# A change to a kernel

A Trainium2 kernel in raw Bass. Each change is traced through the code before it is run; then its result is given, and at the end why.

## The inputs

From the reference program:

~~~python
kernel_name = 'mk_seq_preln_d1_jaxref_r8_f6f91c'
~~~

The reference program's inputs, by name, type and shape:

~~~text
L0_attn_x: float32 [16, 256, 128]
L0_attn_Wd_q_w: float32 [128, 64]
L0_attn_Wd_q_b: float32 [64]
L0_attn_Wu_q_w: float32 [64, 128]
L0_attn_Wu_q_b: float32 [128]
L0_attn_Wq_r_w: float32 [64, 128]
L0_attn_Wq_r_b: float32 [128]
L0_attn_Wk_r_w: float32 [128, 128]
L0_attn_Wk_r_b: float32 [128]
L0_attn_Wd_kv_w: float32 [128, 64]
L0_attn_Wd_kv_b: float32 [64]
L0_attn_Wu_k_w: float32 [64, 128]
L0_attn_Wu_k_b: float32 [128]
L0_attn_Wu_v_w: float32 [64, 128]
L0_attn_Wu_v_b: float32 [128]
L0_attn_Wo_w: float32 [128, 128]
L0_attn_Wo_b: float32 [128]
L0_ffn_gate_w: float32 [128, 24]
L0_ffn_gate_b: float32 [24]
L0_ffn_w1: float32 [24, 128, 512]
L0_ffn_b1: float32 [24, 512]
L0_ffn_w2: float32 [24, 512, 128]
L0_ffn_b2: float32 [24, 128]
~~~

## The kernel

This version passes the check below. Parts that the changes do not touch are left out, as marked.

~~~python
from contextlib import ExitStack
import numpy as np
import concourse.bass as bass
from concourse import mybir
F32 = mybir.dt.float32
BF16 = mybir.dt.bfloat16
U32 = mybir.dt.uint32
I32 = mybir.dt.int32
ALU = mybir.AluOpType
ACT = mybir.ActivationFunctionType
AX = mybir.AxisListType
P = 128
NB, S, D = 16, 256, 128
H, HD = 16, 8
DQ = 64
NE, DF, TOPK = 24, 512, 2
FC = DF // P
QT = S // P
T = NB * S
NT = T // P
# ... lines 21 to 27 stand in the diff
REG = T + P
ROWW = D + 4
TILES = (TOPK * T + NE * (P - 1)) // P
UNROLL, SLOTS = 8, 8
TILES = -(-TILES // UNROLL) * UNROLL
# ... lines 33 to 45 left out
W_KR = W_U + 5 * P
W_O = W_KR + 2 * P
# ... lines 48 to 60 stand in the diff
    c[:, C_ID:C_ID + P] = np.eye(P)
# ... lines 62 to 81 left out
def build(nc, x_in, w_in, r_in, b2_in, w1_in, w2_in, c_in, rows_in, out):
    with ExitStack() as ctx:
        def sb(name, shape, dt=F32):
            return ctx.enter_context(nc.sbuf_tensor(name, shape, dt))
        def ps(name, shape):
            return ctx.enter_context(nc.psum_tensor(name, shape, F32))
# ... lines 88 to 93 stand in the diff
        consts = sb("consts", [P, NCONST])
        wts = sb("wts", [P, NW])
        brow = sb("brow", [P, NR])
        w1 = sb("w1", [P, NE, DF + D])
        w2 = sb("w2", [P, NE, FC, D])
        rows = sb("rows", [P, NT, TOPK], U32)
        top_all = sb("top_all", [P, NT, TOPK])
# ... lines 101 to 112 stand in the diff
        turn1 = sb("turn1", [P, 2 * S])
        turn2 = sb("turn2", [P, 2 * S])
        qk = sb("qk", [P, 2 * S])
        rest = sb("rest", [P, 2 * S])
# ... lines 117 to 123 stand in the diff
        mrow = [sb(f"mrow{i}", [NP * NG, S], BF16) for i in range(2)]
        pr = [sb(f"pr{i}", [P, NG, QT, S]) for i in range(2)]
        sums = sb("sums", [P, S])
        outT = sb("outT", [P, S])
# ... lines 128 to 131 left out
        st2 = sb("st2", [P, QT, 6])
# ... lines 133 to 138 stand in the diff
        top8 = sb("top8", [P, QT, 8])
# ... lines 140 to 155 left out
        gates = sb("gates", [P, NT, TOPK])
        gtmp = sb("gtmp", [P, 2, NT])
# ... lines 158 to 165 stand in the diff
        s2 = [ps(f"s2_{i}", [P, QT, S]) for i in range(2)]
        pv = ps("pv", [P, 2, S])
        pa = ps("pa", [P, 512])
        pm = ps("pm", [P, 512])
        pb = ps("pb", [P, 512])
        tps = [pa, pb]
# ... lines 172 to 181 stand in the diff
        SPREAD = 16 * (NP + 1)
        HALF = H // 2
        ld_x0, ld_id, ld_c, ld_w, ld_x, ld_r, ld_w1, ld_b2, ld_w2 = (sem(n) for n in (
            "ld_x0", "ld_id", "ld_c", "ld_w", "ld_x", "ld_r", "ld_w1", "ld_b2", "ld_w2"))
        set_v, set_p, bias_st = sem("set_v"), sem("set_p"), sem("bias_st")
# ... lines 187 to 194 stand in the diff
        spread_in = [sem(f"spread_in{i}") for i in range(2)]
        s2_full, exp_done, pv_full, norm_st = sem("s2_full"), sem("exp_done"), sem("pv_full"), sem("norm_st")
        ln1_st, rstd1_st, xn_done, xb_done = sem("ln1_st"), sem("rstd1_st"), sem("xn_done"), sem("xb_done")
        xT_full, xT_done, ct_full, ct_done = sem("xT_full"), sem("xT_done"), sem("ct_full"), sem("ct_done")
        r1_full, r1_done, r2_full, r2_done = sem("r1_full"), sem("r1_done"), sem("r2_full"), sem("r2_done")
# ... lines 200 to 206 stand in the diff
        plan_st, table_full, table_done, pads_out, ends_done = sem("plan_st"), sem("table_full"), sem("table_done"), sem("pads_out"), sem("ends_done")
        gate_st, gexp_done = sem("gate_st"), sem("gexp_done")
# ... lines 209 to 215 left out
        def wait(eng, s, value):
            if isinstance(value, int) and value <= 0:
                return
            eng.wait_ge(s, value)
        def known_count(eng, value):
            return value if isinstance(value, int) else eng.compute_val(value)
        def wait_apart(eng, s, value):
            if isinstance(value, int):
                wait(eng, s, value)
                return
            value = known_count(eng, value)
            eng.wait_ge(ld_c, 16)
            eng.wait_ge(s, value)
# ... lines 229 to 256 left out
        class Held:
            def __init__(self, b):
                known = isinstance(b, int)
# ... lines 260 to 268 stand in the diff
            with eng.Fori(0, (last - first) // 4) as i:
# ... lines 270 to 275 left out
        def _(sp):
# ... lines 277 to 287 left out
            def store_parts(m):
                done, read = known_count(sp, m + 1), known_count(sp, m * SPREAD)
                wait(sp, part3_done, done)
                for half in range(2):
                    wait(sp, spread_in[half], read)
                sp.dma_start(parts_out.rearrange("z i (p s) -> p (z i) s", s=S),
                             qkp[:, :, :, :].rearrange("p z i s -> p (z i) s")).then_inc(stored_parts, 16)
            def spread_rows(m, s, half):
# ... lines 296 to 305 left out
                for i in range(NP):
                    sp.dma_start(qrows[s][w * i:w * (i + 1), hs, :],
                                 q.rearrange("i (d f) -> d i f", d=HD)[:, :, fs]).then_inc(spread_in[half], 16)
            def add_maxima(m, s, j):
# ... lines 310 to 345 stand in the diff
                    sp.dma_start(w2[:, e:e + 4, :, :], w2v[:, e:e + 4, :, :]).then_inc(ld_w2, 16)
            sp.wait_ge(s2_full, NB * H)
# ... lines 348 to 373 left out
        def _(pe):
            def pass1(m, s, h):
                if h % HALF == 0:
                    wait(pe, spread_in[h // HALF], (m + 1) * SPREAD)
                wait(pe, max_done, m * H + (h - 1))
                for t in range(QT):
                    mm = nc.tensor.matmul(s1[h % 2][:, t, :], qrows[s][0:KR, h, t * P:(t + 1) * P],
                                          krows[s][0:KR, h, :], start=True, stop=True)
                mm.then_inc(s1_full, 1)
            def turn_max(m, s, j):
                wait(pe, split_done, m * NQ + (j + 1))
                wait(pe, mt_done, m * NQ + j)
                for t in range(QT):
                    mm = nc.tensor.matmul(mturn[:, t * P:(t + 1) * P], mxp[j % 2][:, t, :, :].rearrange("p i g -> p (i g)"),
                                          ident16[:, :], start=True, stop=True)
                mm.then_inc(mt_full, 1)
            def pass2(b, s, h):
                if h % NG == 0:
                    wait(pe, max_in[h // NG], (b + 1) * 16)
                wait(pe, exp_done, b * H + (h - 1))
                for t in range(QT):
# ... lines 395 to 413 stand in the diff
                for t in range(QT):
                    mm = nc.tensor.transpose(pb[:, t * P:(t + 1) * P], xn[:, t, :], ident)
# ... lines 416 to 450 left out
            def rank(b):
# ... lines 452 to 457 left out
                nc.tensor.matmul(pa[:, w:w + NE], one16[:, :], chosen[:, 1, :], start=False, stop=True,
                                 skip_group_check=True).then_inc(rank_full, 1)
            def step(b, s):
# ... lines 461 to 482 stand in the diff
                            rotary(b + 2, 1, r2_full, pb)
                        elif (q, g) == (0, 3):
# ... lines 485 to 505 left out
            for m in range(2):
# ... lines 507 to 512 left out
                rotary(m, 1, r2_full, lead_banks[1])
# ... lines 514 to 519 stand in the diff
            pe.wait_ge(r1_done, 2)
            rotary(2, 0, r1_full, pb)
            pe.wait_ge(set_v, 7)
# ... lines 523 to 531 stand in the diff
            pe.wait_ge(rank_done, NB + 1)
# ... lines 533 to 566 left out
        def _(act):
# ... lines 568 to 573 left out
            def take_maxima(m, j):
                wait(act, mt_full, m * NQ + (j + 1))
                if j < 2:
                    wait(act, max_in[j + 2], m * 16)
                else:
                    wait(act, max_in[j - 2], (m + 1) * 16)
                nc.scalar.copy(mrow[j % 2][:, :], mturn).then_inc(mt_done, 1)
# ... lines 581 to 590 left out
            def take_ct(b):
                wait(act, ct_full, b + 1)
# ... lines 593 to 612 stand in the diff
            def step(b, s):
# ... lines 614 to 656 stand in the diff
            nc.scalar.activation(gtmp[:, 1, :], gtmp[:, 0, :], ACT.Exp).then_inc(gexp_done, 1)
# ... lines 658 to 680 left out
        def _(dve):
# ... lines 682 to 706 stand in the diff
                dve.wait_ge(ln1_st, first + last)
                for t in range(first, last):
                    nc.vector.bn_aggr(mv1[:, t, :], st1[:, t, :]).then_inc(ln1_st, 1)
            def normalise_x(b):
                dve.wait_ge(rstd1_st, 2 if b < 2 else 4)
                wait(dve, xT_full, b)
                for t in range(QT):
                    last = nc.vector.tensor_scalar(xn[:, t, :], x_all[:, bass.ds(b * QT + t, 1), :].rearrange("p o d -> p (o d)"),
                                                   mv1[:, bass.ds(b * QT + t, 1), 0:1].rearrange("p o d -> p (o d)"),
                                                   rstd1[:, bass.ds(b * QT + t, 1)], ALU.subtract, ALU.mult)
                last.then_inc(xn_done, 1)
# ... lines 718 to 723 left out
            def take_qk(b, bank):
                wait(dve, qk_full, b + 1)
# ... lines 726 to 749 stand in the diff
                wait(dve, wo_full, b + 1)
# ... lines 751 to 814 left out
            def step(b, s):
                held = Held(b)
                for h in range(H):
                    q, g = divmod(h, NG)
# ... lines 819 to 836 stand in the diff
                        elif (q, g) == (0, 1):
# ... lines 838 to 852 left out
# ... lines 853 to 874 stand in the diff
                        elif (q, g) == (1, 1) and not straight:
                            choose_rows(b - 2, s)
                        elif (q, g) == (1, 2) and not straight:
# ... lines 878 to 889 stand in the diff
                        elif (q, g) == (3, 3) and isinstance(b, int) and b == NB:
                            dve.wait_ge(x2T_full, NB)
# ... lines 892 to 897 left out
            nc.vector.memset(vm[0][:, :, :, :], 0.0).then_inc(set_v, 1)
            nc.vector.memset(pay[:, :, :, D:ROWW], 0.0).then_inc(set_v, 1)
# ... lines 900 to 906 stand in the diff
            nc.vector.tensor_copy(tri16[:, :], consts[:, C_TRI:C_TRI + P]).then_inc(set_v, 1)
# ... lines 908 to 914 stand in the diff
                nc.vector.tensor_scalar(biasqk[:, i, :], consts[:, C_COS:C_COS + S], wts[:, c + 1:c + 2], wts[:, c:c + 1],
                                        ALU.mult, ALU.add).then_inc(bias_st, 1)
            dve.wait_ge(bias_st, 2)
            for i in range(2):
# ... lines 919 to 947 stand in the diff
            link(nc.vector.tensor_tensor(count[:, 0, :], after, consts[:, C_BASE:C_BASE + NE], ALU.subtract))
# ... lines 949 to 1012 left out
        def _(pool):
            def deviation(mv, ve, rstd, done, before):
# ... lines 1015 to 1017 left out
                nc.gpsimd.tensor_tensor(rstd, ve, powers[:, 0, 0:n], ALU.pow).then_inc(done, 1)
# ... lines 1019 to 1027 stand in the diff
                nc.gpsimd.tensor_tensor(xs, xs, brow[:, None, R_O:R_O + D].broadcast_to([P, QT, D]), ALU.add).then_inc(xb_done, 1)
# ... lines 1029 to 1036 left out
            def third_part(b):
# ... lines 1038 to 1078 stand in the diff
                        nc.gpsimd.indirect_dma_start(
                            dispatched, bass.IndirectOffsetOnAxis(ap=pos[:, n:n + 1], axis=0),
                            pay[:, t, k, :], None).then_inc(sent, 16)
            def step(b, s):
# ... lines 1083 to 1131 stand in the diff
                t = Tile(turn, k, -1)
# ... lines 1133 to 1143 left out
def kernel(**inputs):
# ... lines 1145 to 1148 left out
    def turned(w):
        return w.reshape(*w.shape[:-1], D // 2, 2)[..., ::-1].reshape(w.shape)
    def col(v):
        return v.reshape(-1, 1)
# ... lines 1153 to 1167 stand in the diff
              "constants": shape_constants(), "rows": result_rows()}
# ... lines 1169 to 1176 left out
~~~

## The check

Each version is built for the chip and then run in the instruction-level simulator with its race detector on. The run must end, and the outputs must be finite and agree with the reference within bounds. A version can fail by a data race, a semaphore race, a deadlock, NaN or inf, wrong values, a read of memory that it has not written, or a refusal by the build. The simulator fills memory that was never written with NaN and refuses most reads of bytes that still belong to an earlier tile.

## Change 1, to the kernel above

~~~diff
--- before.py
+++ after.py
@@ -21,7 +21,7 @@
 NG = 4
 NQ = H // NG
 NP = 3
-QW = NG * HD
+VW = 32
 KR = NP * NP * HD
 SCALE = float(H + 2 * DQ) ** -0.5
 EPS = 1e-5
@@ -48,13 +48,13 @@
 W_G = W_O + P
 W_B1 = W_G + NE
 W_B = W_B1 + NE * FC
-NW = W_B + 7
-R_V, R_O, R_G = 0, P, 2 * P
+NW = W_B + 8
+R_O, R_G = 0, P
 NR = R_G + NE
 def by_dimension():
     return np.arange(D).reshape(H, HD).T.reshape(-1)
-def by_half():
-    return np.arange(D).reshape(H // 8, NG, 2, HD).transpose(0, 2, 1, 3).reshape(-1)
+def by_tile():
+    return np.arange(D).reshape(2, 2, NG, HD).transpose(0, 2, 1, 3).reshape(-1)
 def shape_constants():
     c = np.zeros((P, NCONST), np.float32)
     p = np.arange(P)
@@ -88,6 +88,7 @@
         def sem(name):
             return ctx.enter_context(nc.semaphore(name))
         dispatched = nc.dram_tensor("dispatched", ((NE + 1) * REG, ROWW), F32, kind="Internal").ap()
+        weighed_out = nc.dram_tensor("weighed_out", (2, P, S), F32, kind="Internal").ap()
         parts_out = nc.dram_tensor("parts_out", (2, NP, D * S), BF16, kind="Internal").ap()
         results = nc.dram_tensor("results", (TOPK * T, D), F32, kind="Internal").ap()
         x_all = sb("x_all", [P, NT, D])
@@ -101,12 +102,13 @@
         tri16 = sb("tri16", [P, P], BF16)
         one16 = sb("one16", [P, P], BF16)
         ident16 = sb("ident16", [P, P], BF16)
-        powers = sb("powers", [P, 2, NT])
+        powers = sb("powers", [P, 3, NT])
         biasqk = sb("biasqk", [P, 2, S])
         st1 = sb("st1", [P, NT, 6])
         mv1 = sb("mv1", [P, NT, 2])
         ve1 = sb("ve1", [P, NT])
         rstd1 = sb("rstd1", [P, NT])
+        shift1 = sb("shift1", [P, NT])
         xn = sb("xn", [P, QT, D])
         xnT = sb("xnT", [P, S])
         ct = sb("ct", [P, S])
@@ -117,7 +119,7 @@
         weighed_sb = sb("weighed_sb", [P, 2, S])
         qkp = sb("qkp", [P, 2, NP, S], BF16)
         vst = sb("vst", [P, QT, D])
-        vm = [sb(f"vm{i}", [P, QT, NQ, NG * 2 * QW]) for i in range(2)]
+        vm = [sb(f"vm{i}", [P, QT, H, VW]) for i in range(2)]
         mx = [sb(f"mx{i}", [P, QT, NG]) for i in range(2)]
         mrest = sb("mrest", [P, QT, NG])
         mxp = [sb(f"mxp{i}", [P, QT, NP, NG], BF16) for i in range(2)]
@@ -133,6 +135,7 @@
         mv2 = sb("mv2", [P, QT, 2])
         ve2 = sb("ve2", [P, QT])
         rstd2 = sb("rstd2", [P, QT])
+        shift2 = sb("shift2", [P, QT])
         pay = sb("pay", [P, QT, TOPK, ROWW])
         xn2T = sb("xn2T", [P, S])
         sc = sb("sc", [P, QT, NE])
@@ -158,8 +161,8 @@
         tin = [sb(f"tin{i}", [P, ROWW]) for i in range(SLOTS)]
         ridx = [sb(f"ridx{i}", [P, 1], U32) for i in range(SLOTS)]
         tT = [turn1[:, 0:P], turn2[:, 0:P]]
-        w1s = [vm[i // 2][:, :, :, :].rearrange("p t j f -> p (t j f)")[:, i % 2 * (DF + D):(i % 2 + 1) * (DF + D)]
-               for i in range(4)]
+        w1s = [vm[i][:, :, :, :].rearrange("p t h f -> p (t h f)")[:, 0:DF + D] for i in range(2)]
+        w1s += [sb(f"w1s{i}", [P, DF + D])[:, :] for i in range(2)]
         hT = [pr[i][:, :, 0, 0:P] for i in range(2)]
         yo = [pr[i // NG][:, i % NG, 1, 0:D] for i in range(SLOTS)]
         s1 = [ps(f"s1_{i}", [P, QT, S]) for i in range(2)]
@@ -172,10 +175,10 @@
         hps = s2
         yps = s1
         lead_banks = [pa, *(bank[:, :, :].rearrange("p t s -> p (t s)") for bank in s2)]
-        def own_columns(i, first):
+        def own_columns(i, first, n):
             v = vm[i][:, :, :, :]
             return bass.AP(tensor=v.tensor, offset=v.offset + first,
-                           ap=[v.ap[0], [NG * 2 * QW, QT * NQ], [2 * QW + HD, NG], [1, HD]])
+                           ap=[v.ap[0], [2 * VW, QT * H // 2], [VW + VW // 2, 2], [1, n]])
         ident = consts[:, C_ID:C_ID + P]
         mturn = pm[0:NP * NG, 0:S]
         IN_USE = 2 * H * S // DF
@@ -187,8 +190,10 @@
         id_done = sem("id_done")
         pad_st = sem("pad_st")
         s1_full, max_done, split_st, split_done = sem("s1_full"), sem("max_done"), sem("split_st"), sem("split_done")
+        weighed_st, nums_in, sums_in, shift_st = sem("weighed_st"), sem("nums_in"), sem("sums_in"), sem("shift_st")
+        obias_full, obias_st = sem("obias_full"), sem("obias_st")
         mt_full, mt_done = sem("mt_full"), sem("mt_done")
-        sums_done, nums_done, inv_st, pv_done = sem("sums_done"), sem("nums_done"), sem("inv_st"), sem("pv_done")
+        inv_st, pv_done = sem("inv_st"), sem("pv_done")
         max_in = [sem(f"max_in{j}") for j in range(NQ)]
         part1_done, rest_done, part2_done, part3_done = sem("part1_done"), sem("rest_done"), sem("part2_done"), sem("part3_done")
         stored_parts, neg_st = sem("stored_parts"), sem("neg_st")
@@ -200,7 +205,7 @@
         turn_st, qk_full, qk_done = sem("turn_st"), sem("qk_full"), sem("qk_done")
         v_full, vst_done, v_done = sem("v_full"), sem("vst_done"), sem("v_done")
         wo_full, x2_done, ln2_st, rstd2_st, xn2_done = sem("wo_full"), sem("x2_done"), sem("ln2_st"), sem("rstd2_st"), sem("xn2_done")
-        centred, twin_done, xc_done = sem("centred"), sem("twin_done"), sem("xc_done")
+        shift1_st = sem("shift1_st")
         x2T_full, x2T_done, gate_full, sc_done = sem("x2T_full"), sem("x2T_done"), sem("gate_full"), sem("sc_done")
         top_st, chosen_done, rank_full, rank_done = sem("top_st"), sem("chosen_done"), sem("rank_full"), sem("rank_done")
         pos_st, idx_done, sent = sem("pos_st"), sem("idx_done"), sem("sent")
@@ -260,9 +265,13 @@
                 self.attend, self.lead, self.project, self.prepare = (not known or b + i < NB for i in range(4))
                 self.route, self.send = (not known or 0 <= b - i < NB for i in (1, 2))
         def leading(b, s, q):
+            return (b, s, q + 3) if q < 1 else (b + 1, 1 - s, q - 1)
+        def turning(b, s, q):
             return (b, s, q + 2) if q < 2 else (b + 1, 1 - s, q - 2)
-        def turning(b, s, q):
-            return (b, s, q + 1) if q < NQ - 1 else (b + 1, 1 - s, 0)
+        def leads(held, q):
+            return held.attend if q < 1 else held.lead
+        def turns(held, q):
+            return held.attend if q < 2 else held.lead
         SP_PADS = NE // 2
         def pad(eng, first, last):
             eng.wait_ge(ends_done, 1)
@@ -310,36 +319,61 @@
                 turned = known_count(sp, m * NQ + (j + 1))
                 wait(sp, mt_done, turned)
                 sp.dma_start(qrows[s][KR:KR + NP, NG * j:NG * j + NG, :], mrow[j % 2][:, :]).then_inc(max_in[j], 16)
+            def store_weighed(b):
+                done, read = known_count(sp, b + 1), known_count(sp, b * 16)
+                wait(sp, pv_done, done)
+                wait(sp, nums_in, read)
+                wait(sp, sums_in, read)
+                sp.dma_start(weighed_out.rearrange("r p s -> p r s"), weighed_sb[:, :, :]).then_inc(weighed_st, 16)
+            def load_weighed(b):
+                stores, used = known_count(sp, (b + 1) * 16), known_count(sp, b)
+                wait(sp, weighed_st, stores)
+                wait(sp, norm_st, used)
+                rows_out = weighed_out.rearrange("r (c i x) s -> (r c i) (x s)", c=NG, i=2)
+                sp.dma_start(sums[:, :], rows_out[:, None, 0:S].broadcast_to([H, HD, S])).then_inc(sums_in, 16)
+                wait(sp, wo_full, used)
+                sp.dma_start(outT[:, :], rows_out[:, S:(HD + 1) * S]).then_inc(nums_in, 16)
             def step(b, s):
                 held = Held(b)
-                for q in range(NQ):
-                    if held.lead if q == NQ - 1 else held.attend:
-                        add_maxima(*turning(b, s, q))
-                    if q == 0 and held.lead and not (isinstance(b, int) and b == 0):
-                        spread_rows(b + 1, 1 - s, 1)
-                    if q == 1 and held.project and not (isinstance(b, int) and b < 2):
-                        e = (b - 2) * (NE // (NB - 4))
-                        sp.dma_start(w1[:, bass.ds(e, NE // (NB - 4)), 0:DF], w1v[:, bass.ds(e, NE // (NB - 4)), :]).then_inc(ld_w1, 16)
-                    if q == 1 and isinstance(b, int) and b < 2:
-                        e = slice(b * NE // 2, (b + 1) * NE // 2)
-                        sp.dma_start(w1[:, e, DF:DF + D], b2_in.partition_broadcast(P).rearrange("p (e d) -> p e d", e=NE)[:, e, :]
-                                     ).then_inc(ld_b2, 16)
-                    if q == 1 and isinstance(b, int) and NB - 4 <= b < NB:
-                        n = (NE - IN_USE) // 4
-                        e = IN_USE + n * (b - (NB - 4))
-                        sp.dma_start(w2[:, e:e + n, :, :], w2v[:, e:e + n, :, :]).then_inc(ld_w2, 16)
-                    if q == 2 and held.project:
-                        store_parts(b + 2)
+                known = isinstance(b, int)
+                if held.lead and not (known and b == 0):
+                    spread_rows(b + 1, 1 - s, 1)
+                if held.route:
+                    store_weighed(b - 1)
+                if held.attend:
+                    add_maxima(*turning(b, s, 0))
+                if held.route:
+                    load_weighed(b - 1)
+                if held.attend:
+                    add_maxima(*turning(b, s, 1))
+                if held.project and not (known and b < 2):
+                    e = (b - 2) * (NE // (NB - 4))
+                    sp.dma_start(w1[:, bass.ds(e, NE // (NB - 4)), 0:DF], w1v[:, bass.ds(e, NE // (NB - 4)), :]).then_inc(ld_w1, 16)
+                if known and b < 2:
+                    e = slice(b * NE // 2, (b + 1) * NE // 2)
+                    sp.dma_start(w1[:, e, DF:DF + D], b2_in.partition_broadcast(P).rearrange("p (e d) -> p e d", e=NE)[:, e, :]
+                                 ).then_inc(ld_b2, 16)
+                if known and NB - 4 <= b < NB:
+                    n = (NE - IN_USE) // 4
+                    e = IN_USE + n * (b - (NB - 4))
+                    sp.dma_start(w2[:, e:e + n, :, :], w2v[:, e:e + n, :, :]).then_inc(ld_w2, 16)
+                if held.project:
+                    store_parts(b + 2)
+                if held.lead:
+                    add_maxima(*turning(b, s, 2))
                 if held.project:
                     spread_rows(b + 2, s, 0)
+                if held.lead:
+                    add_maxima(*turning(b, s, 3))
             sp.wait_ge(neg_st, 2)
             store_parts(0)
             for half in range(2):
                 spread_rows(0, 0, half)
             store_parts(1)
             add_maxima(0, 0, 0)
-            for half in range(2):
-                spread_rows(1, 1, half)
+            spread_rows(1, 1, 0)
+            add_maxima(0, 0, 1)
+            spread_rows(1, 1, 1)
             pipeline(sp, step)
             def second_weights(first, last):
                 for e in range(first, last, 4):
@@ -395,19 +429,20 @@
                     mm = nc.tensor.matmul(s2[h % 2][:, t, :], krows[s][0:KR + NP, h, t * P:(t + 1) * P],
                                           qrows[s][0:KR + NP, h, :], start=True, stop=True)
                 mm.then_inc(s2_full, 1)
-            def weigh(b, s, h):
-                r, i = divmod(h // 2, NG)
-                if h == 0:
+            def weigh(b, s, j, t):
+                r, i = divmod(j, 2)
+                if j == 0 and t == 0:
                     wait(pe, v_done, b + 1)
                     wait(pe, pv_done, b)
-                wait(pe, exp_done, b * H + (h + 2))
-                for t in range(QT):
-                    for c in range(2):
-                        mm = nc.tensor.matmul(pv[2 * QW * c:2 * QW * (c + 1), r, :],
-                                              vm[s][:, t, 2 * r + c, 2 * QW * i:2 * QW * (i + 1)],
-                                              pr[h // NG % 2][:, h % NG + c, t, :],
-                                              start=(i == 0 and t == 0), stop=(i == NG - 1 and t == QT - 1), skip_group_check=True)
+                wait(pe, exp_done, b * H + NG * (j + 1))
+                for c in range(NG):
+                    mm = nc.tensor.matmul(pv[VW * c:VW * (c + 1), r, :], vm[s][:, t, (r * NG + c) * 2 + i, :],
+                                          pr[j % 2][:, c, t, :],
+                                          start=(i == 0 and t == 0), stop=(i == 1 and t == QT - 1), skip_group_check=True)
                 mm.then_inc(pv_full, 2)
+            def out_bias():
+                pe.wait_ge(vst_done, 2)
+                nc.tensor.matmul(pb[:, 0:D], sums[:, 0:D], wts[:, W_O:W_O + P], start=True, stop=True).then_inc(obias_full, 1)
             def x_turned(b):
                 wait(pe, xn_done, b + 1)
                 wait(pe, vst_done, b)
@@ -461,22 +496,22 @@
                 held = Held(b)
                 for h in range(H):
                     q, g = divmod(h, NG)
-                    if held.attend if q < 2 else held.lead:
+                    if leads(held, q):
                         m, ms, j = leading(b, s, q)
                         pass1(m, ms, NG * j + g)
                     if held.attend:
                         pass2(b, s, h)
-                    if g == 1 and (held.lead if q == NQ - 1 else held.attend):
+                    if g == 1 and turns(held, q):
                         turn_max(*turning(b, s, q))
                     if held.send and (q, g) == (1, 1):
                         rank(b - 2)
                     if held.prepare and (q, g) == (2, 1):
                         x_turned(b + 3)
-                    if g % 2 == 1:
-                        if q == 0 and held.route:
-                            weigh(b - 1, 1 - s, H - NG + g - 1)
-                        elif q > 0 and held.attend:
-                            weigh(b, s, h - NG - 1)
+                    if q == 0 and g == 1 and held.route:
+                        for t in range(QT):
+                            weigh(b - 1, 1 - s, NQ - 1, t)
+                    if q > 0 and g % 2 == 1 and held.attend:
+                        weigh(b, s, q - 1, g // 2)
                     if held.project:
                         if (q, g) == (0, 0):
                             wait(pe, r1_done, b + 3)
@@ -514,6 +549,9 @@
                 wait(pe, qk_done, m)
                 plain(m, lead_banks[2])
                 values(m)
+            pe.wait_ge(bias_st, 5)
+            out_bias()
+            pe.wait_ge(obias_st, 1)
             x_turned(2)
             compress(2)
             pe.wait_ge(ct_done, 3)
@@ -523,9 +561,10 @@
             pe.wait_ge(id_done, 1)
             for h in range(NG):
                 pass1(0, 0, h)
-            turn_max(0, 0, 0)
-            for h in range(NG, 2 * NG):
-                pass1(0, 0, h)
+            for j in range(2):
+                for g in range(NG):
+                    pass1(0, 0, NG * (j + 1) + g)
+                turn_max(0, 0, j)
             pe.wait_ge(qk_done, 2)
             pipeline(pe, step)
             pe.wait_ge(plan_st, PLAN)
@@ -593,20 +632,28 @@
                 nc.scalar.activation(ct[:, :], pb[:, 0:S], ACT.Identity, bias=wts[:, W_B:W_B + 1]).then_inc(ct_done, 1)
             def take_weighted(b):
                 wait(act, pv_full, (b + 1) * H)
+                wait(act, weighed_st, b * 16)
                 nc.scalar.copy(weighed_sb[:, :, :], pv[:, :, :]).then_inc(pv_done, 1)
-            def spread_sums(b):
-                wait(act, pv_done, b + 1)
-                wait(act, norm_st, b)
-                for j in range(NQ):
-                    r = QW * (2 * (j % 2) + 1)
-                    last = nc.scalar.copy(sums[QW * j:QW * (j + 1), :], weighed_sb[r:r + QW, j // 2, :])
-                last.then_inc(sums_done, 1)
-            def spread_weighted(b):
-                wait(act, wo_full, b)
-                for j in range(NQ):
-                    r = 2 * QW * (j % 2)
-                    last = nc.scalar.copy(outT[QW * j:QW * (j + 1), :], weighed_sb[r:r + QW, j // 2, :])
-                last.then_inc(nums_done, 1)
+            def take_values(b):
+                wait(act, v_full, b + 1)
+                wait(act, v_done, b)
+                nc.scalar.copy(vst[:, :, :], pb[:, 0:S].rearrange("p (t d) -> p t d", t=QT)).then_inc(vst_done, 1)
+            def normalise_x(b):
+                if isinstance(b, int) and b < 5:
+                    act.wait_ge(shift1_st, 6)
+                wait_apart(act, xT_full, b)
+                for t in range(QT):
+                    last = nc.scalar.activation(xn[:, t, :], x_all[:, bass.ds(b * QT + t, 1), :].rearrange("p o d -> p (o d)"),
+                                                ACT.Identity, bias=shift1[:, bass.ds(b * QT + t, 1)],
+                                                scale=rstd1[:, bass.ds(b * QT + t, 1)])
+                last.then_inc(xn_done, 1)
+            def normalise_rows(b):
+                wait_apart(act, sent, b * (QT * TOPK * 16))
+                wait_apart(act, shift_st, (b + 1) * 2)
+                for t in range(QT):
+                    last = nc.scalar.activation(pay[:, t, :, 0:D], x_all[:, bass.ds(b * QT + t, 1), :].broadcast_to([P, TOPK, D]),
+                                                ACT.Identity, bias=shift2[:, t:t + 1], scale=rstd2[:, t:t + 1])
+                last.then_inc(xn2_done, 1)
             def take_x2T(b):
                 wait(act, x2T_full, b + 1)
                 nc.scalar.copy(xn2T[:, :], pa[:, 0:S]).then_inc(x2T_done, 1)
@@ -614,43 +661,44 @@
                 held = Held(b)
                 for h in range(H):
                     q, g = divmod(h, NG)
-                    if g == 1 and (held.lead if q == NQ - 1 else held.attend):
+                    if g == 2 and turns(held, q):
                         m, _, j = turning(b, s, q)
                         take_maxima(m, j)
                     if held.attend:
                         exponents(b, h)
+                    if held.route and (q, g) == (3, 2):
+                        normalise_rows(b - 1)
                     if held.route and (q, g) == (3, 3) and not (isinstance(b, int) and b == NB):
                         take_x2T(b - 1)
                     if held.project:
-                        if (q, g) == (1, 1):
+                        if (q, g) == (1, 0):
                             first_part(b + 2)
                         elif (q, g) == (1, 3):
+                            take_values(b + 2)
                             second_part(b + 2)
                     if held.prepare:
-                        if (q, g) == (2, 1):
-                            wait(act, vst_done, b + 3)
+                        if (q, g) == (0, 0):
+                            normalise_x(b + 3)
+                        elif (q, g) == (2, 1):
                             take_xT(b + 3)
                         elif (q, g) == (2, 3):
                             take_ct(b + 3)
                     if held.route:
-                        if (q, g) == (0, 3):
+                        if (q, g) == (0, 2):
                             take_weighted(b - 1)
-                            spread_sums(b - 1)
-                        elif (q, g) == (1, 2):
-                            spread_weighted(b - 1)
             act.wait_ge(ld_id, 16)
             nc.scalar.copy(ident16[:, :], ident).then_inc(id_done, 1)
             act.wait_ge(ld_w, 32)
             for m in range(2):
-                wait(act, vst_done, m)
                 take_xT(m)
                 take_ct(m)
                 first_part(m)
+                take_values(m)
                 second_part(m)
-            act.wait_ge(vst_done, 2)
             take_xT(2)
             take_ct(2)
             take_maxima(0, 0)
+            take_maxima(0, 1)
             pipeline(act, step)
             pad(act, SP_PADS, NE)
             act.wait_ge(gate_st, 1)
@@ -682,25 +730,9 @@
             def maximum(m, s, j, g):
                 h = NG * j + g
                 wait(dve, s1_full, m * H + (h + 1))
+                if g == 0:
+                    wait(dve, split_done, m * NQ + (j - 1))
                 nc.vector.tensor_reduce(mx[j % 2][:, :, g], s1[h % 2][:, :, :], AX.X, ALU.max).then_inc(max_done, 1)
-            def split_first(m, j):
-                n = m * NQ + j
-                wait(dve, max_done, m * H + NG * (j + 1))
-                wait(dve, mt_full, n - 1)
-                nc.vector.tensor_copy(mxp[j % 2][:, :, 0, :], mx[j % 2][:, :, :]).then_inc(split_st, 1)
-            def split_second(m, j):
-                x, xp = mx[j % 2][:, :, :], mxp[j % 2]
-                wait(dve, split_st, (m * NQ + j) * 3 + 1)
-                nc.vector.tensor_tensor(xp[:, :, 1, :], x, xp[:, :, 0, :], ALU.subtract).then_inc(split_st, 1)
-                nc.vector.tensor_tensor(mrest[:, :, :], x, xp[:, :, 0, :], ALU.subtract).then_inc(split_st, 1)
-            def split_third(m, j):
-                xp = mxp[j % 2]
-                wait(dve, split_st, (m * NQ + j) * 3 + 3)
-                nc.vector.tensor_tensor(xp[:, :, 2, :], mrest[:, :, :], xp[:, :, 1, :], ALU.subtract).then_inc(split_done, 1)
-            def split_maxima(m, j):
-                split_first(m, j)
-                split_second(m, j)
-                split_third(m, j)
             def stats_x(first, last):
                 for t in range(first, last):
                     nc.vector.bn_stats(st1[:, t, :], x_all[:, t, :]).then_inc(ln1_st, 1)
@@ -726,24 +758,14 @@
                 wait(dve, turn_st, (b + 1) * 2)
                 wait(dve, rest_done, b)
                 nc.vector.tensor_tensor(qk[:, :], bank[:, :], turn1[:, :], ALU.add).then_inc(qk_done, 1)
-            def leave(b):
-                wait(dve, part1_done, b + 1)
-                wait(dve, part3_done, b)
-                nc.vector.tensor_tensor(rest[:, :].rearrange("p (z s) -> p z s", z=2), qk[:, :].rearrange("p (z s) -> p z s", z=2),
-                                        qkp[:, :, 0, :], ALU.subtract).then_inc(rest_done, 1)
-            def take_values(b):
-                wait(dve, v_full, b + 1)
-                wait(dve, v_done, b)
-                nc.vector.tensor_tensor(vst[:, :, :], pb[:, 0:S].rearrange("p (t d) -> p t d", t=QT),
-                                        brow[:, None, R_V:R_V + P].broadcast_to([P, QT, D]), ALU.add).then_inc(vst_done, 1)
             INV = 4
             def invert_sums(b, t):
                 if t == 0:
-                    wait(dve, sums_done, b + 1)
+                    wait(dve, sums_in, (b + 1) * 16)
                 some = sums[:, t * S // INV:(t + 1) * S // INV]
                 nc.vector.reciprocal(some, some).then_inc(inv_st, 1)
             def normalise_out(b):
-                wait(dve, nums_done, b + 1)
+                wait(dve, nums_in, (b + 1) * 16)
                 wait(dve, inv_st, (b + 1) * INV)
                 nc.vector.tensor_tensor(outT[:, :], outT[:, :], sums[:, :], ALU.mult).then_inc(norm_st, 1)
             def take_out(b):
@@ -819,18 +841,13 @@
                     straight = isinstance(b, int) and b >= NB
                     if isinstance(b, int) and b == 0 and q < 2 and g == 0:
                         stats_x((10 + 3 * q) * QT, (13 + 3 * q) * QT)
-                    if held.project and (q, g) == (1, 2):
-                        leave(b + 2)
                     if held.project and (q, g) == (1, 0):
                         take_qk(b + 2, pb)
                     if held.route and (q, g) == (3, 0):
                         row_means(b - 1)
-                    leads = held.attend if q < 2 else held.lead
-                    m, ms, j = leading(b, s, q)
-                    if leads:
+                    if leads(held, q):
+                        m, ms, j = leading(b, s, q)
                         maximum(m, ms, j, g)
-                        if g == NG - 1:
-                            split_first(m, j)
                     if held.send:
                         if (q, g) == (0, 0):
                             gate_scores(b - 2)
@@ -853,22 +870,17 @@
                     if held.project:
                         if (q, g) == (0, 1):
                             take_rotary(b + 2, r2_full, turn2, C_SIN, r2_done, False, pb)
-                        elif (q, g) == (1, 3):
-                            take_values(b + 2)
                     if held.prepare and (q, g) == (3, 2):
                         take_rotary(b + 3, r1_full, turn1, C_COS, r1_done, True, pb)
                     if held.route:
-                        if (q, g) == (1, 1):
+                        if (q, g) == (2, 0):
                             invert_sums(b - 1, 0)
                             invert_sums(b - 1, 1)
-                        elif (q, g) == (1, 3):
+                        elif (q, g) == (2, 1):
                             invert_sums(b - 1, 2)
-                        elif (q, g) == (2, 0):
                             invert_sums(b - 1, 3)
                         elif (q, g) == (2, 3):
                             take_out(b - 1)
-                    if leads and g == NG - 1:
-                        split_second(m, j)
                     if held.send:
                         if (q, g) == (0, 3):
                             mark(b - 2)
@@ -878,12 +890,10 @@
                             place(b - 2)
                     if isinstance(b, int) and b == NB - 1 and (q, g) == (2, 0):
                         make_padding()
-                    if leads and g == NG - 1:
-                        split_third(m, j)
                     if held.send and (q, g) == (0, 3):
                         mark_tokens(b - 2)
                     if held.route:
-                        if (q, g) == (2, 0):
+                        if (q, g) == (2, 1):
                             normalise_out(b - 1)
                         elif (q, g) == (2, 3):
                             row_stats(b - 1)
@@ -900,7 +910,7 @@
             dve.wait_ge(ld_x0, 16)
             stats_x(0, 2 * QT)
             dve.wait_ge(set_v, 1)
-            nc.vector.memset(own_columns(0, QW), 1.0).then_inc(set_v, 1)
+            nc.vector.memset(own_columns(0, 0, 1), 1.0).then_inc(set_v, 1)
             normalise_x(0)
             nc.vector.memset(vm[1][:, :, :, :], 0.0).then_inc(set_v, 1)
             dve.wait_ge(ld_c, 16)
@@ -908,7 +918,7 @@
             nc.vector.tensor_copy(one16[:, :], consts[:, C_ONE:C_ONE + P]).then_inc(set_v, 1)
             nc.vector.tensor_copy(rk[1][:, QT, :], consts[:, C_BASE:C_BASE + NE]).then_inc(rank_done, 1)
             dve.wait_ge(set_v, 4)
-            nc.vector.memset(own_columns(1, QW), 1.0).then_inc(set_v, 1)
+            nc.vector.memset(own_columns(1, 0, 1), 1.0).then_inc(set_v, 1)
             dve.wait_ge(ld_w, 32)
             for i in range(2):
                 c = W_B + 1 + 3 * i
@@ -919,29 +929,25 @@
                 c = W_B + 1 + 3 * i
                 nc.vector.scalar_tensor_tensor(biasqk[:, i, :], consts[:, C_SIN:C_SIN + S], wts[:, c + 2:c + 3],
                                                biasqk[:, i, :], ALU.mult, ALU.add).then_inc(bias_st, 1)
+            nc.vector.tensor_copy(sums[:, 0:D], wts[:, W_B + 7:W_B + 8].broadcast_to([P, D])).then_inc(bias_st, 1)
             take_rotary(0, r1_full, turn1, C_COS, r1_done, True, lead_banks[0])
             normalise_x(1)
             take_rotary(0, r2_full, turn2, C_SIN, r2_done, False, lead_banks[1])
             dve.wait_ge(ld_x, 32)
             stats_x(2 * QT, 4 * QT)
             take_qk(0, lead_banks[2])
-            dve.wait_ge(ld_r, 16)
-            take_values(0)
-            leave(0)
             stats_x(4 * QT, 10 * QT)
             take_rotary(1, r1_full, turn1, C_COS, r1_done, True, lead_banks[0])
             take_rotary(1, r2_full, turn2, C_SIN, r2_done, False, lead_banks[1])
             take_qk(1, lead_banks[2])
-            take_values(1)
-            leave(1)
             normalise_x(2)
+            dve.wait_ge(ld_r, 16)
+            dve.wait_ge(obias_full, 1)
+            nc.vector.tensor_tensor(brow[:, R_O:R_O + D], pb[:, 0:D], brow[:, R_O:R_O + D], ALU.add).then_inc(obias_st, 1)
             take_rotary(2, r1_full, turn1, C_COS, r1_done, True, pb)
-            for g in range(NG):
-                maximum(0, 0, 0, g)
-            split_maxima(0, 0)
-            for g in range(NG):
-                maximum(0, 0, 1, g)
-            split_maxima(0, 1)
+            for j in range(NQ - 1):
+                for g in range(NG):
+                    maximum(0, 0, j, g)
             pipeline(dve, step)
             after = rk[(NB - 1) % 2][:, QT, :]
             dve.wait_ge(rank_done, NB + 1)
@@ -1019,9 +1025,33 @@
             def deviation_rows(b):
                 wait(pool, ln2_st, (b + 1) * 2 * QT)
                 deviation(mv2[:, :, 1], ve2[:, :], rstd2[:, :], rstd2_st, b * 2)
+                wait_apart(pool, xn2_done, b)
+                nc.gpsimd.tensor_tensor(shift2[:, :], mv2[:, :, 0], powers[:, 2, 0:QT], ALU.mult).then_inc(shift_st, 1)
+                wait(pool, rstd2_st, (b + 1) * 2)
+                wait_apart(pool, shift_st, b * 2 + 1)
+                nc.gpsimd.tensor_tensor(shift2[:, :], shift2[:, :], rstd2[:, :], ALU.mult).then_inc(shift_st, 1)
             def deviation_x(first, last, before):
                 pool.wait_ge(ln1_st, 2 * last)
                 deviation(mv1[:, first:last, 1], ve1[:, first:last], rstd1[:, first:last], rstd1_st, before)
+                nc.gpsimd.tensor_tensor(shift1[:, first:last], mv1[:, first:last, 0], powers[:, 2, 0:last - first], ALU.mult).then_inc(shift1_st, 1)
+                pool.wait_ge(rstd1_st, before + 2)
+                pool.wait_ge(shift1_st, before + 1)
+                nc.gpsimd.tensor_tensor(shift1[:, first:last], shift1[:, first:last], rstd1[:, first:last], ALU.mult).then_inc(shift1_st, 1)
+            def split_maxima(m, j):
+                x, xp, n = mx[j % 2][:, :, :], mxp[j % 2], m * NQ + j
+                wait_apart(pool, max_done, m * H + NG * (j + 1))
+                wait_apart(pool, mt_full, n - 1)
+                nc.gpsimd.tensor_copy(xp[:, :, 0, :], x).then_inc(split_st, 1)
+                wait(pool, split_st, n * 3 + 1)
+                nc.gpsimd.tensor_tensor(mrest[:, :, :], x, xp[:, :, 0, :], ALU.subtract).then_inc(split_st, 1)
+                nc.gpsimd.tensor_tensor(xp[:, :, 1, :], x, xp[:, :, 0, :], ALU.subtract).then_inc(split_st, 1)
+                wait(pool, split_st, n * 3 + 3)
+                nc.gpsimd.tensor_tensor(xp[:, :, 2, :], mrest[:, :, :], xp[:, :, 1, :], ALU.subtract).then_inc(split_done, 1)
+            def leave(b):
+                wait(pool, part1_done, b + 1)
+                wait(pool, part3_done, b)
+                nc.gpsimd.tensor_tensor(rest[:, :].rearrange("p (z s) -> p z s", z=2), qk[:, :].rearrange("p (z s) -> p z s", z=2),
+                                        qkp[:, :, 0, :], ALU.subtract).then_inc(rest_done, 1)
             def add_out_bias(b):
                 wait_apart(pool, xn_done, b + 1)
                 xs = x_all[:, bass.ds(b * QT, QT), :]
@@ -1038,41 +1068,20 @@
                 wait(pool, part2_done, b + 1)
                 nc.gpsimd.tensor_tensor(qkp[:, :, 2, :], rest[:, :].rearrange("p (z s) -> p z s", z=2),
                                         qkp[:, :, 1, :], ALU.subtract).then_inc(part3_done, 1)
-            def normalise_rows(b):
+            def give_values(b, s):
+                wait_apart(pool, vst_done, b + 1)
+                wait_apart(pool, pv_full, (b - 1) * H)
+                nc.gpsimd.tensor_copy(own_columns(s, 1, HD),
+                                      vst[:, :, :].rearrange("p t (n i d) -> p (t n) i d", n=H // 2, i=2)).then_inc(v_done, 1)
+            def send(b, s):
                 wait_apart(pool, sent, b * (QT * TOPK * 16))
-                tokens = [pay[:, :, k, 0:D] for k in range(TOPK)]
-                rstd = rstd2[:, :, None].broadcast_to([P, QT, D])
-                wait_apart(pool, rstd2_st, (b + 1) * 2)
-                nc.gpsimd.tensor_tensor(tokens[1], x_all[:, bass.ds(b * QT, QT), :], mv2[:, :, 0:1].broadcast_to([P, QT, D]),
-                                        ALU.subtract).then_inc(centred, 1)
-                wait(pool, centred, b + 1)
-                nc.gpsimd.tensor_tensor(tokens[0], tokens[1], rstd, ALU.mult).then_inc(xn2_done, 1)
-            def twin_rows(b):
-                wait(pool, rstd2_st, (b + 1) * 2)
-                second = pay[:, :, 1, 0:D]
-                nc.gpsimd.tensor_tensor(second, second, rstd2[:, :, None].broadcast_to([P, QT, D]), ALU.mult).then_inc(twin_done, 1)
-            def normalise_x(b):
-                if isinstance(b, int) and b < 5:
-                    pool.wait_ge(rstd1_st, 8 if b == 4 else 6)
-                wait_apart(pool, xT_full, b)
-                nc.gpsimd.tensor_tensor(xn[:, :, :], x_all[:, bass.ds(b * QT, QT), :],
-                                        mv1[:, bass.ds(b * QT, QT), 0:1].broadcast_to([P, QT, D]), ALU.subtract).then_inc(xc_done, 1)
-                wait_apart(pool, xc_done, b - 2)
-                nc.gpsimd.tensor_tensor(xn[:, :, :], xn[:, :, :], rstd1[:, bass.ds(b * QT, QT), None].broadcast_to([P, QT, D]),
-                                        ALU.mult).then_inc(xn_done, 1)
-            def give_values(b, s):
-                wait(pool, vst_done, b + 1)
-                wait_apart(pool, pv_full, (b - 1) * H)
-                nc.gpsimd.tensor_copy(own_columns(s, 0),
-                                      vst[:, :, :].rearrange("p t (j g d) -> p (t j) g d", j=NQ, g=NG)).then_inc(v_done, 1)
-            def send(b, s):
-                wait(pool, twin_done, b + 1)
                 nc.gpsimd.tensor_copy(pay[:, :, :, D].bitcast(U32),
                                       rows[:, bass.ds(b * QT, QT), :]).then_inc(idx_done, 1)
                 wait(pool, idx_done, b + 1)
                 if isinstance(b, int) and b == NB - 1:
                     pool.wait_ge(pads_out, 16 * (NE + 1))
                 wait_apart(pool, pos_st, (b + 1) * 3)
+                wait_apart(pool, xn2_done, b + 1)
                 for t in range(QT):
                     for k in range(TOPK):
                         n = t * TOPK + k
@@ -1083,49 +1092,60 @@
                 held = Held(b)
                 if isinstance(b, int) and b == 1:
                     deviation_x(10 * QT, NT, 6)
+                if held.attend:
+                    split_maxima(*turning(b, s, 0)[::2])
                 if held.project:
                     sum_turns(b + 2)
                 if held.lead:
                     give_values(b + 1, 1 - s)
-                if held.prepare:
-                    normalise_x(b + 3)
+                if held.attend:
+                    split_maxima(*turning(b, s, 1)[::2])
                 if held.project:
+                    leave(b + 2)
                     third_part(b + 2)
+                if held.lead:
+                    split_maxima(*turning(b, s, 2)[::2])
                 if held.send:
                     send(b - 2, s)
                 if held.project:
                     add_out_bias(b + 2)
+                if held.lead:
+                    split_maxima(*turning(b, s, 3)[::2])
                 if held.route:
                     deviation_rows(b - 1)
-                    normalise_rows(b - 1)
-                    twin_rows(b - 1)
                 if held.prepare:
                     add_biases(b + 3)
             def minus_one(i):
                 nc.gpsimd.memset(spread[64:96, i, 1, :, :].rearrange("p h s -> p (h s)"), -1.0).then_inc(neg_st, 1)
             nc.gpsimd.memset(powers[:, 0, :], -0.5).then_inc(set_p, 1)
             nc.gpsimd.memset(powers[:, 1, :], EPS).then_inc(set_p, 1)
-            pool.wait_ge(set_p, 2)
+            nc.gpsimd.memset(powers[:, 2, :], -1.0).then_inc(set_p, 1)
+            pool.wait_ge(set_p, 3)
             minus_one(0)
             pool.wait_ge(neg_st, 1)
             deviation_x(0, 2 * QT, 0)
-            pool.wait_ge(rstd1_st, 2)
+            pool.wait_ge(shift1_st, 2)
             minus_one(1)
             pool.wait_ge(neg_st, 2)
             pool.wait_ge(set_v, 7)
             pool.wait_ge(ld_r, 16)
             pool.wait_ge(bias_st, 4)
             for m in range(2):
-                add_out_bias(m)
                 add_biases(m)
                 sum_turns(m)
                 if m == 0:
                     deviation_x(2 * QT, 4 * QT, 2)
+                leave(m)
                 third_part(m)
                 if m == 0:
                     give_values(0, 0)
+            deviation_x(4 * QT, 10 * QT, 4)
             add_biases(2)
-            deviation_x(4 * QT, 10 * QT, 4)
+            pool.wait_ge(obias_st, 1)
+            for m in range(2):
+                add_out_bias(m)
+            for j in range(2):
+                split_maxima(0, j)
             pool.wait_ge(ld_x, 32)
             pipeline(pool, step)
             def tile_step(turn, k):
@@ -1153,15 +1173,15 @@
     def heads(w):
         return w[..., by_dimension()]
     upper = np.concatenate([heads(a["attn_Wu_q_w"]), heads(a["attn_Wq_r_w"]), heads(turned(a["attn_Wq_r_w"]))], 1)
-    lower = np.concatenate([heads(a["attn_Wu_k_w"]), a["attn_Wu_v_w"][:, by_half()]], 1)
+    lower = np.concatenate([heads(a["attn_Wu_k_w"]), a["attn_Wu_v_w"][:, by_tile()]], 1)
     b1 = a["ffn_b1"].reshape(NE, FC, P).transpose(2, 0, 1).reshape(P, NE * FC)
     weights = np.concatenate([
         a["attn_Wd_q_w"], a["attn_Wd_kv_w"], np.pad(upper, ((0, DQ), (0, 0))), np.pad(lower, ((DQ, 0), (0, 0))),
-        heads(a["attn_Wk_r_w"]), heads(turned(a["attn_Wk_r_w"])), a["attn_Wo_w"][by_half()], a["ffn_gate_w"], b1,
+        heads(a["attn_Wk_r_w"]), heads(turned(a["attn_Wk_r_w"])), a["attn_Wo_w"][by_tile()], a["ffn_gate_w"], b1,
         col(np.concatenate([a["attn_Wd_q_b"], a["attn_Wd_kv_b"]])),
         col(heads(a["attn_Wu_q_b"])), col(heads(a["attn_Wq_r_b"])), col(heads(turned(a["attn_Wq_r_b"]))),
-        col(heads(a["attn_Wu_k_b"])), col(heads(a["attn_Wk_r_b"])), col(heads(turned(a["attn_Wk_r_b"])))], 1)
-    bias_rows = np.concatenate([a["attn_Wu_v_b"][by_half()], a["attn_Wo_b"], a["ffn_gate_b"]])
+        col(heads(a["attn_Wu_k_b"])), col(heads(a["attn_Wk_r_b"])), col(heads(turned(a["attn_Wk_r_b"]))), col(a["attn_Wu_v_b"][by_tile()])], 1)
+    bias_rows = np.concatenate([a["attn_Wo_b"], a["ffn_gate_b"]])
     w1 = a["ffn_w1"].transpose(1, 0, 2).reshape(P, NE * DF)
     w2 = a["ffn_w2"].reshape(NE, FC, P, D).transpose(2, 0, 1, 3).reshape(P, NE * FC * D)
     arrays = {"x": x, "weights": weights, "bias_rows": bias_rows, "second_bias": a["ffn_b2"].reshape(-1), "w1": w1, "w2": w2,
~~~

### Trace

1. Inventory, in diff order.
 - Constants: `QW` goes, `VW = 32` comes, `NW = W_B + 8`, `R_V` goes, `by_tile` replaces `by_half`.
 - Buffers: DRAM `weighed_out`; `powers` third row; `shift1`, `shift2`; `vm` halved; two own `w1s` tiles; new `own_columns`.
 - Semaphores: `weighed_st`, `nums_in`, `sums_in`, `shift_st`, `shift1_st`, `obias_*`.
 - Schedule: `leading` and `turning` move one group earlier.
 - SP: `store_weighed`, `load_weighed`, reordered `step`.
 - PE: `weigh` in four 32-column tiles, `out_bias`.
 - ACT: `take_values`, `normalise_x`, `normalise_rows`.
 - DVE: loses splits, `leave`, values. Pool: gains `split_maxima`, `leave`, shifts; loses the normalising.
 - Host: weight columns and bias order.

2. Layout of `vm`. `own_columns` steps `2 * VW` = 64 over 16 pairs (1024 elements, all of `QT*H*VW`) and 48 within a pair. The even slot has its one at column 0 and values at 1..8; the odd slot has 16 and 17..24 of its own 32 columns. Each tile is otherwise zeroed. Accumulating i=0 and i=1 into one 32-row quadrant puts sums in rows 0 and 16 and numerators in 1..8 and 17..24.
 The slot is (r·4+c)·2+i and the probability is head 4j+c with j=2r+i, so head 8r+4i+c. `by_tile` reshapes (r,i,c,d) and transposes to (r,c,i,d), which is the order `vst` is unpacked in. Values and `W_o` rows agree.

3. Are the PSUM groups legal? `pv` is one 2 KiB bank. Outputs start at 0, 32, 64, 96 with 32 columns, the column tiles the Trainium skill (TensorE page) allows. `start` at j=0,t=0 clears bits per quadrant; at j=2 it clears the bank's bits again, after j=1,t=1 closed r=0. Data stays, as the PSUM page states. Different column tiles may write one bank together.

4. Can `exponents` overwrite `pr` early? `pv_full` now rises by 2 per t, while each t reads all four heads, so a per-pair wait on it would be too weak. The wait itself is left out. But group q+1 writes `pr[(q+1)%2]` only after its `s2_full`, and `pass2` of head 4q+4 is issued after `weigh(b, s, q-1, 1)` at (q,3). Matmuls complete in program order, so the reads precede. Group 3 is read at (0,1) of the next step, before head 4. The total per batch remains 8·2=16.

5. `weighed_out`. `store_weighed(b)` waits `pv_done` b+1 and both loads at 16b; `take_weighted(b)` waits `weighed_st` 16b before rewriting `weighed_sb`. `load_weighed(b)` waits 16(b+1), `norm_st` b and `wo_full` b. The view `(r c i) (x s)` has x=16: `0:S` is the sum, `S:9S` eight numerators. Sixteen rows of eight fill 128 partitions in `W_o` order. A destination of [128,256] against [16,2048] has equal counts; the existing `mrow` transfer has a 3x4 against 12 split and builds.

6. First load: does it collide with the bias use of `sums`? DVE copies bias column `W_B + 7` into `sums`, `bias_st` reaches 5, PE reads it in `out_bias`. `load_weighed(0)` needs `weighed_st` 16, hence `pv_done`, hence `pv_full` 16 from later matmuls on PE. Ordered. Columns: one plus three plus three makes seven, so the value bias sits at `W_B+7`. The matmul gives the bias times `W_o` in every row, and softmax weights sum to one, so moving it is exact in algebra. `pb` is free by `vst_done` 2 and next written after `obias_st` 1. Pool waits `obias_st` before `add_out_bias`.

7. Splits on Pool. For n=4m+j, `split_st` gains three per n; waits 3n+1 and 3n+3 cover the reads. `mx` reuse: DVE waits `split_done` n-1, meaning n-2 has finished. `mxp` reuse waits `mt_full` n-1. All operands are SBUF. Prologue: DVE maxima j=0,1,2, splits 0,1, turns 0,1, then step 0 handles turn (0,2) and maximum (0,3). Middle: q=1 leads (b+1,0), turns (b,3). Last: at b=15 `lead` is false; only q=0 leads and q=0,1 turn, matching Pool, ACT and SP.

8. Deadlock across step b. SP first spreads half 1 of b+1 (heads of b-1 are done), then waits `pv_done` b, which ACT gives at (0,2) after PE's `weigh` at (0,1). PE needs `max_in[2]` only at h=8, after this. Pool's first act is split (b,2), needed at (0,1); `give_values` then waits for that same `weigh`. ACT at (1,0) waits for DVE's `take_qk`, which needs Pool's `sum_turns`, early in its list. Split (b+1,1) follows `send(b-2)`, whose `xn2_done` came in step b-1. ACT at (3,2) waits Pool's `deviation_rows`, which needs DVE's `row_stats` at (2,3). No cycle appears. PE's placement of the output product and the second transpose is left out; the moved `normalise_out` at (2,1) and `normalise_rows` at (3,2) would matter only if those PE calls stood earlier.

9. `shift1` for later batches. ACT waits `shift1_st` 6 at b=3,4, covering batches through 9. Batches 10 to 15 need 8, from Pool's step 1, and no direct wait is there. ACT uses batch 10 in step 7; Pool's later splits in step 1 reach ACT through `split_done`, PE and `mt_full`. GpSimd is FIFO per core, each core has its own partitions, and the split's completion needs all cores. Ordered by chain, several steps ahead.

10. `rstd2` is rewritten before `wait_apart(pool, xn2_done, b)`. Does ACT still read it? In step B, `send(B-2)` waited `xn2_done` B-1 just before, which is precisely the previous normalising. `shift2` waits explicitly. `pay`: ACT waits `sent`, and took the previous `x2T_full` itself; Pool's index write waits `sent` and the send waits `xn2_done`.

11. `xn_done` is now raised by DVE for 0..2 and by ACT from 3; ACT's first waits `xT_full` 3, after DVE's third. `leave` on Pool waits `part1_done`, and `take_qk` waits `rest_done`, so `qk` is safe. `take_values` waits `v_done`.

12. Space: `vm` frees 8 KiB, the two `w1s` tiles take 5 KiB, `brow` shrinks. `w1s[1]` now lies in `vm[1]`, last read for batch 15; tile work follows a plan built from batch 15's results, after that read.

13. Weighing: every traced hazard closes. The riskiest new access is `rstd1`/`shift1` read by ACT for batches above 9, closed through `split_done` and `mt_full`; next is the regrouped `weigh`, closed by PE order before `pass2`. Remaining doubt lies in left-out PE placements and register-addressed scale and bias on ACT. The forecast is a pass.

Verdict before the run: it passes the check (chance of passing: 75 in 100).

### Result

The version passed the check. It also gave the right result on a Trainium2 chip.

## Why change 1 passed

A near version failed with a data race:

~~~text
RaceCondition: Serialization hazard (Pool instruction with Q7 core 4 writing SBUF partitions 64-79 then Pool instruction with Q7 core 0 writing SBUF partitions 64-79): the earlier instruction is Pool instruction #13 and engine Pool is only synchronized with Pool instructions through #12 when the current instruction issues; two Q7 cores both reading, or both writing, the same 16 SBUF partitions at the same time can corrupt data and hang the Pool engine (seen on trn2 hardware). Make the Pool engine wait for the earlier instruction's completion before it issues the current one.
Earlier instruction:
[cut]
~~~

From that version to this one:

~~~diff
--- before.py
+++ after.py
@@ -1125,5 +1125,5 @@
             pool.wait_ge(neg_st, 1)
             deviation_x(0, 2 * QT, 0)
-            pool.wait_ge(rstd1_st, 2)
+            pool.wait_ge(shift1_st, 2)
             minus_one(1)
             pool.wait_ge(neg_st, 2)
~~~

The near version breaks in the Pool prologue. `deviation_x` used to end with the `ALU.pow` that raises `rstd1_st`, so `pool.wait_ge(rstd1_st, 2)` covered its last instruction. The change appends two products on `shift1`. The second is issued after waits on `rstd1_st` and on the first product, and only `shift1_st` reaching 2 shows that the second has finished.

The next compute instruction is `minus_one(1)`, a memset on `spread[64:96, ...]`. Cores are counted from the operand's start partition, so core 0 writes 64-79 there. In the `shift1` product, which starts at partition 0, core 4 writes 64-79. The skill's GPSIMD page says nothing holds back the next Pool instruction while other cores finish the last one. The hazard of two cores on the same 16 partitions is stated by the message.

The near version kept `pool.wait_ge(rstd1_st, 2)`, already met inside `deviation_x`. Its message fits: Pool is synchronized through #12, and #13, by the repaired wait the second `shift1` product, is still open while core 0 writes 64-79. `pool.wait_ge(shift1_st, 2)` closes exactly that. In the kernel before the change, the old last instruction was the one waited on. The near version on a chip: not run.

The trace in hindsight. The forecast was right, but no step examined `minus_one(1)` after the lengthened `deviation_x`, the place where a near version fails.

Step 9 is false in "each core has its own partitions": for `spread[64:96, ...]`, core 0 writes 64-79, which core 4 writes for an operand starting at 0. The operands step 9 discusses do start at 0, so its chain holds.

Step 8 is false for b = 1 in "Pool's first act is split (b,2)": `deviation_x(10 * QT, NT, 6)` precedes it.

Step 13's "every traced hazard closes" leaves `deviation_x` followed by `minus_one(1)` in the Pool prologue untraced. Step 4 relies on the exponents' wait on `s2_full`, left out, and step 8 on left-out PE placements. The run settles that the build accepts the register-addressed scale and bias, and that the left-out placements do not deadlock.

To carry over. When instructions are appended to a Pool helper, check that the wait before the next Pool instruction whose operand starts at another partition names the helper's new last increment, because its cores are counted from that start.
